# A change to a kernel

A Trainium2 kernel in Tile for eight cores. Each change is traced through the code before it is run; then its result is given, and at the end why.

## The inputs

From the reference program:

~~~python
kernel_name = 'mk_recurrent_d1_jaxref_r8_0b3c7f'
~~~

The reference program's inputs, by name, type and shape, before any split over the cores:

~~~text
L0_attn_hidden_states: bfloat16 [2, 1024, 512]
L0_attn_Wq: bfloat16 [4096, 512]
L0_attn_Wk: bfloat16 [1024, 512]
L0_attn_Wv: bfloat16 [1024, 512]
L0_attn_Wo: bfloat16 [512, 4096]
L0_attn_Wg: bfloat16 [4096, 512]
L0_attn_Win: bfloat16 [32, 512]
L0_attn_dt_bias: bfloat16 [32]
L0_attn_A_log_bias: bfloat16 [32]
L0_attn_gnorm_w: bfloat16 [128]
L0_ffn_gate: bfloat16 [8, 16]
L0_ffn_kernel: bfloat16 [512, 512]
L0_ffn_bias: bfloat16 [512]
L0_ffn_lora_A: bfloat16 [16, 32, 512]
L0_ffn_lora_B: bfloat16 [16, 512, 32]
L0_ffn_lora_A_shared: bfloat16 [32, 512]
L0_ffn_lora_B_shared: bfloat16 [512, 32]
~~~

## The kernel

This version passes the check below.

~~~python
import numpy as np
import ml_dtypes
from concourse import bass, mybir
BF = mybir.dt.bfloat16
F32 = mybir.dt.float32
F16 = mybir.dt.float16
ACT = mybir.ActivationFunctionType
ALU = mybir.AluOpType
ALL = ("core_a", "core_b", "hbm")
GROUPS = [list(range(8))]
def input_shard_spec():
    return {
        "L0_attn_Wq": (ALL, None),
        "L0_attn_Wk": (ALL, None),
        "L0_attn_Wv": (ALL, None),
        "L0_attn_Wg": (ALL, None),
        "L0_attn_Win": (ALL, None),
        "L0_attn_Wo": (None, ALL),
        "L0_attn_dt_bias": (ALL,),
        "L0_attn_A_log_bias": (ALL,),
        "L0_ffn_kernel": (None, ALL),
        "L0_ffn_bias": (ALL,),
        "L0_ffn_lora_B": (None, ALL, None),
        "L0_ffn_lora_B_shared": (ALL, None),
    }
def bf(a):
    return np.asarray(a, np.float32).astype(ml_dtypes.bfloat16)
def rope_tables():
    inv = 1.0 / 10000.0 ** (np.arange(0, 128, 2, dtype=np.float32) / 128)
    ang = np.arange(1024, dtype=np.float32)[:, None] * inv
    cos = np.concatenate([np.cos(ang)] * 2, -1).T
    sin = np.concatenate([-np.sin(ang), np.sin(ang)], -1).T
    return np.ascontiguousarray(cos), np.ascontiguousarray(sin)
def kernel(tc, ins, outs):
    from contextlib import ExitStack
    with ExitStack() as es:
        build(tc, {k: v for k, v in ins.items()}, outs[0], es)
PIECES = [(0, 4), (4, 4), (8, 4), (12, 2), (14, 1), (15, 1)]
def build(tc, ins, out, es):
    nc = tc.nc
    V, A, P, T, S = nc.vector, nc.scalar, nc.gpsimd, nc.tensor, nc.sync
    g = {k[3:]: v for k, v in ins.items()}
    x = g["attn_hidden_states"]
    pid = nc.sync.partition_id()
    ii = np.arange(128)
    cos_np, sin_np = rope_tables()
    c_id = nc.inline_tensor(bf(np.eye(128)), "c_id")
    c_tri = nc.inline_tensor((ii[:, None] <= ii[None, :]).astype(np.float32), "c_tri")
    c_trs = nc.inline_tensor((ii[:, None] > ii[None, :]).astype(np.float32), "c_trs")
    c_neg = nc.inline_tensor(bf(np.where(ii[:, None] > ii[None, :], -1e30, 0.0)), "c_neg")
    c_cos = nc.inline_tensor(cos_np, "c_cos")
    c_sin = nc.inline_tensor(sin_np, "c_sin")
    rr0 = np.zeros((128, 4, 128), np.float32)
    ll0 = np.zeros((128, 2, 128), np.float32)
    ll0[0:3] = 1.0
    for r in range(3, 23):
        rr0[r, (r - 3) % 4] = 1.0
    for r in range(1, 64):
        ll0[22 + r, 0, r] = 1.0
        ll0[22 + r, 1, 64 + r] = 1.0
        for half in range(2):
            rr0[22 + r, :, 64 * half : 64 * half + r] = -1e30
    ll0[86, 0, 64:] = 1.0
    rr0[86, :, 0:64] = -1e30
    c_rr = nc.inline_tensor(bf(rr0.reshape(128, 512)), "c_rr")
    c_ll = nc.inline_tensor(bf(ll0.reshape(128, 256)), "c_ll")
    sel = np.zeros((16, 4, 128), np.float32)
    for kt in range(4):
        for p in range(128):
            sel[4 * kt + p // 32, kt, p] = 1.0
    c_sel = nc.inline_tensor(bf(sel.reshape(16, 512)), "c_sel")
    dl = (ii[:, None] % 32 == np.arange(32)[None, :]).astype(np.float32)
    c_dl = nc.inline_tensor(bf(dl), "c_dl")
    const = es.enter_context(tc.tile_pool(name="const", bufs=1))
    work = es.enter_context(tc.tile_pool(name="work", bufs=2))
    ps = es.enter_context(tc.tile_pool(name="ps", bufs=1, space=bass.MemoryType.PSUM))
    dram = es.enter_context(tc.tile_pool(name="dram", bufs=1, space=bass.MemoryType.DRAM))
    def ct(shape, dt, name, tag=None, bufs=1):
        return const.tile(shape, dt, name=name, tag=tag or name, bufs=bufs)
    def wt(shape, dt, name, bufs=2):
        return work.tile(shape, dt, name=name, tag=name, bufs=bufs)
    def pt(tag, shape=(128, 512), dt=F32):
        if tag == "pa":
            rot[0] += 1
            tag = f"pa{rot[0] % 4}"
        return ps.tile(list(shape), dt, name=tag, tag=tag, bufs=1)
    rot = [0]
    early = ["pa", "pa", "psY", "pa", "pa"]
    turn = [0]
    def pe(shape=(128, 512), dt=F32):
        if not early:
            return pt("pa", shape, dt)
        turn[0] += 1
        return pt(early[turn[0] % len(early)], shape, dt)
    def load(eng, name, src, shape, dt=BF, tag=None, bufs=1):
        t = ct(shape, dt, name, tag, bufs)
        eng.dma_start(out=t[:], in_=src)
        return t
    ET = mybir.EngineType
    es.enter_context(tc.manual_schedule(engines={ET.PE, ET.Activation, ET.DVE, ET.Pool, ET.SP}))
    xt = ct([128, 2, 512], BF, "xt")
    for b in range(2):
        S.dma_start(out=xt[:, b, :], in_=x[b, bass.ds(pid * 128, 128), :])
    ident = load(A, "ident", c_id[:, :], [128, 128])
    win_n = load(A, "win_n", g["attn_Win"][:, :], [4, 512])
    al_b = load(A, "al_b", g["attn_A_log_bias"][None, :].broadcast_to((128, 4)), [128, 4])
    wk_n = load(A, "wk_n", g["attn_Wk"][:, :], [128, 512])
    dtb_b = load(A, "dtb_b", g["attn_dt_bias"][None, :].broadcast_to((128, 4)), [128, 4])
    wq_n = load(S, "wq_n", g["attn_Wq"].rearrange("(h p) k -> p h k", p=128), [128, 4, 512], tag="t4", bufs=4)
    cosT = ct([128, 1024], F32, "cosT")
    sinT = ct([128, 1024], F32, "sinT")
    S.dma_start(out=cosT[0:64, 0:512], in_=c_cos[0:64, 0:512])
    S.dma_start(out=sinT[0:64, 0:512], in_=c_sin[0:64, 0:512])
    wv_n = load(S, "wv_n", g["attn_Wv"][:, :], [128, 512])
    rrc = load(S, "rrc", c_rr[:, :].rearrange("r (h i) -> r h i", h=4), [128, 4, 128])
    llc = load(S, "llc", c_ll[:, :].rearrange("r (s j) -> r s j", s=2), [128, 2, 128])
    A.add_instruction(mybir.InstLoadActFuncSet(act_func_set_id=6, name=nc.get_next_instruction_name(), engine=ET.Activation))
    mhalf = ct([128, 4], F32, "mhalf")
    V.memset(mhalf[:], -0.5)
    ones_f = ct([128, 128], F32, "ones_f")
    V.memset(ones_f[:], 1.0)
    ones_b = ct([128, 1], BF, "ones_b")
    V.memset(ones_b[:], 1.0)
    LL = ct([128, 2, 16, 128], BF, "LL")
    RR = ct([128, 2, 4, 8, 128], BF, "RR")
    idh = ct([128, 128], F16, "idh")
    V.tensor_copy(out=idh[:], in_=ident[:])
    wqT = ct([128, 4, 512], BF, "wqT")
    wgT = ct([128, 4, 512], BF, "wgT")
    wkT = ct([128, 4, 128], BF, "wkT")
    wvT = ct([128, 4, 128], BF, "wvT")
    wiT = ct([128, 4, 4], BF, "wiT")
    woT = ct([128, 4, 512], BF, "woT")
    def tr_small(dst, src_w):
        tp = pt("pa", (128, 512), BF)
        for k in range(4):
            T.transpose(out=tp[:, k * 128 : (k + 1) * 128], in_=src_w[:, k * 128 : (k + 1) * 128], identity=ident[:])
        A.copy(out=dst[:].rearrange("p k d -> p (k d)"), in_=tp[:])
    def tr_big(dst, src_w, k, eng):
        tp = pe((128, 512), BF)
        for h in range(4):
            T.transpose(out=tp[:, h * 128 : (h + 1) * 128], in_=src_w[:, h, k * 128 : (k + 1) * 128], identity=ident[:])
        (A.copy if eng is A else V.tensor_copy)(out=dst[:, k, :], in_=tp[:])
    xna = [ct([128, 8, 4, 128], F16, f"xna{b}") for b in range(2)]
    mine = [ct([128, 4, 128], F16, f"mine{b}") for b in range(2)]
    st = ct([128, 2, 6], F32, "st")
    mv = ct([128, 2, 2], F32, "mv")
    rs = ct([128, 2], F32, "rs")
    xn = ct([128, 2, 512], F16, "xn")
    vr = ct([128, 2], F32, "vr")
    def var(b):
        V.bn_aggr(out=mv[:, b], in_=st[:, b])
        V.tensor_scalar(out=vr[:, b : b + 1], in0=mv[:, b, 1:2], scalar1=1e-5, scalar2=None, op0=ALU.add)
        P.tensor_tensor(out=rs[:, b : b + 1], in0=vr[:, b : b + 1], in1=mhalf[:, 0:1], op=ALU.pow)
    def norm(b):
        V.tensor_scalar(out=xn[:, b], in0=xt[:, b, :], scalar1=mv[:, b, 0:1], scalar2=rs[:, b : b + 1], op0=ALU.subtract, op1=ALU.mult)
        tp = pt("pa", (128, 512), F16)
        for k in range(4):
            T.transpose(out=tp[:, k * 128 : (k + 1) * 128], in_=xn[:, b, k * 128 : (k + 1) * 128], identity=idh[:])
        return tp
    def own(b, tp):
        V.tensor_copy(out=mine[b][:].rearrange("p k t -> p (k t)"), in_=tp[:])
    def spin(n):
        wp = pt("psY")
        for i in range(n):
            T.matmul(out=wp[:], lhsT=ident[:], rhs=wk_n[:], start=True, stop=True)
    with tc.collective(replica_groups=GROUPS, shared_outs=[t[:] for t in xna], sems=2) as cc:
        tp = pt("pa", (128, 4, 4), BF)
        for k in range(4):
            T.transpose(out=tp[:, k, :], in_=win_n[:, k * 128 : (k + 1) * 128], identity=ident[0:4, 0:4])
        A.copy(out=wiT[:], in_=tp[:])
        tr_small(wkT, wk_n)
        V.bn_stats(out=st[:, 0], in_=xt[:, 0, :])
        var(0)
        V.bn_stats(out=st[:, 1], in_=xt[:, 1, :])
        spin(4)
        tp0 = norm(0)
        var(1)
        own(0, tp0)
        expA = ct([128, 4], F32, "expA")
        A.activation(out=expA[:], in_=al_b[:], func=ACT.Exp)
        tr_big(wqT, wq_n, 0, A)
        own(1, norm(1))
        for b in range(2):
            inc = cc.remote_dma_broadcast_einops(xna[b][:], mine[b][:], remote_sem=cc.sems[b], repeat="R p k t -> S p R k t")
            cc.wait_inc(cc.sems[b], inc, acquire=[xna[b][:]])
    P.tensor_copy(out=cosT[64:128, 0:512], in_=cosT[0:64, 0:512])
    P.tensor_scalar(out=sinT[64:128, 0:512], in0=sinT[0:64, 0:512], scalar1=-1.0, scalar2=None, op0=ALU.mult)
    tri = ct([128, 128], F32, "tri")
    V.tensor_copy(out=tri[0:1, 0:1], in_=mine[1][0:1, 0, 0:1])
    S.dma_start(out=tri[:], in_=c_tri[:, :])
    trs = load(S, "trs", c_trs[:, :], [128, 128], F32)
    neg = load(S, "neg", c_neg[:, :], [128, 128])
    gate_t = load(S, "gate_t", g["ffn_gate"].rearrange("s n -> n s"), [16, 8])
    selc = load(S, "selc", c_sel[:, :], [16, 512])
    dlt = load(S, "dlt", c_dl[:, :], [128, 32])
    wg_n = load(S, "wg_n", g["attn_Wg"].rearrange("(h p) k -> p h k", p=128), [128, 4, 512], tag="t4", bufs=4)
    la = load(S, "la", g["ffn_lora_A"].rearrange("n r i -> (n r) i").rearrange("(t p) i -> p t i", p=128), [128, 4, 512], tag="t4", bufs=4)
    lb = load(S, "lb", g["ffn_lora_B"].rearrange("n o r -> o n r"), [64, 16, 32])
    gnw = load(S, "gnw", g["attn_gnorm_w"][:, None], [128, 1])
    wo_n = load(S, "wo_n", g["attn_Wo"].rearrange("(t p) k -> p t k", p=128), [128, 4, 512], tag="t4", bufs=4)
    las = load(S, "las", g["ffn_lora_A_shared"][:, :], [32, 512])
    lbs = load(S, "lbs", g["ffn_lora_B_shared"][:, :], [64, 32])
    kern = load(S, "kern", g["ffn_kernel"].rearrange("(t p) o -> p t o", p=128), [128, 4, 64])
    fb_b = load(S, "fb_b", g["ffn_bias"][None, :].broadcast_to((128, 64)), [128, 64])
    idf = ct([128, 128], F32, "idf")
    V.tensor_copy(out=idf[:], in_=ident[:])
    for k in range(1, 4):
        tr_big(wqT, wq_n, k, V if k == 2 else A)
    tr_small(wvT, wv_n)
    spin(5)
    A.copy(out=LL[:, 0], in_=llc[:, 0, :].unsqueeze(1).broadcast_to((128, 16, 128)))
    for b in range(2):
        V.tensor_copy(out=RR[:, b], in_=rrc[:].unsqueeze(2).broadcast_to((128, 4, 8, 128)))
    P.tensor_copy(out=LL[:, 1], in_=llc[:, 1, :].unsqueeze(1).broadcast_to((128, 16, 128)))
    kT = ct([128, 2, 1024], F16, "kT")
    ktm = ct([128, 2, 8, 128], BF, "ktm")
    vtm = ct([128, 2, 8, 128], BF, "vtm")
    fsl = ct([128, 2, 8, 64], F32, "fsl")
    qT, sg = {}, {}
    def proj(wT, n0, Q):
        b, q = divmod(Q, 2)
        pp = pe()
        for k in range(4):
            T.matmul(out=pp[:], lhsT=wT[:, k, n0 : n0 + 128], rhs=xna[b][:, 4 * q : 4 * q + 4, k, :], start=k == 0, stop=k == 3)
        return pp
    def rope(pp, cos, sin, dst):
        shape = list(pp.shape)
        held = {}
        def post():
            sw = wt([128, 512], F32, "sw", 3)
            flat = pp.rearrange("p n t -> p (n t)")
            A.copy(out=sw[0:64, :], in_=flat[64:128])
            A.copy(out=sw[64:128, :], in_=flat[0:64])
            m1 = wt([128, 512], F32, "m1", 3)
            swv = sw[:].rearrange("p (n t) -> p n t", n=shape[1])
            m1v = m1[:].rearrange("p (n t) -> p n t", n=shape[1])
            V.tensor_tensor(out=m1v, in0=pp, in1=cos.unsqueeze(1).broadcast_to(shape), op=ALU.mult)
            P.tensor_tensor(out=swv, in0=swv, in1=sin.unsqueeze(1).broadcast_to(shape), op=ALU.mult)
            held["x"] = (m1v, swv)
        def add(eng=V):
            m1v, swv = held["x"]
            eng.tensor_tensor(out=dst, in0=m1v, in1=swv, op=ALU.add)
        return post, add
    def do_v(Q):
        b, q = divmod(Q, 2)
        vp = pe((128, 4, 128))
        for j in range(4):
            for k in range(4):
                T.matmul(out=vp[:, j, :], lhsT=xna[b][:, 4 * q + j, k, :], rhs=wvT[:, k, :], start=k == 0, stop=k == 3)
        return (lambda: A.copy(out=vtm[:, b, 4 * q : 4 * q + 4, :], in_=vp[:])), None
    def do_k(Q):
        b, q = divmod(Q, 2)
        ts = slice(512 * q, 512 * q + 512)
        pp = proj(wkT, 0, Q)
        return rope(pp[:].unsqueeze(1), cosT[:, ts], sinT[:, ts], kT[:, b, ts].unsqueeze(1))
    def do_kt(Q):
        b, q = divmod(Q, 2)
        tp = pe((128, 512), F16)
        for j in range(4):
            c = 4 * q + j
            T.transpose(out=tp[:, j * 128 : (j + 1) * 128], in_=kT[:, b, c * 128 : (c + 1) * 128], identity=idh[:])
        return (lambda: A.copy(out=ktm[:, b, 4 * q : 4 * q + 4, :].rearrange("p c d -> p (c d)"), in_=tp[:])), None
    def proj_heads(wT, u):
        b, c = divmod(u, 8)
        pp = pe((128, 4, 128))
        for h in range(4):
            for k in range(4):
                T.matmul(out=pp[:, h, :], lhsT=wT[:, k, 128 * h : 128 * h + 128], rhs=xna[b][:, c, k, :], start=k == 0, stop=k == 3)
        return pp
    def do_q(u):
        c = u % 8
        qT[u] = ct([128, 4, 128], F16, f"qT{u}", tag="qT", bufs=4)
        ts = slice(128 * c, 128 * c + 128)
        return rope(proj_heads(wqT, u)[:], cosT[:, ts], sinT[:, ts], qT[u][:])
    def do_g(u):
        sg[u] = ct([128, 4, 128], BF, f"sg{u}", tag="sg", bufs=3)
        pp = proj_heads(wgT, u)
        def post():
            th = wt([128, 4, 128], BF, "th")
            A.activation(out=th[:], in_=pp[:], func=ACT.Tanh, scale=0.5)
            V.scalar_tensor_tensor(out=sg[u][:], in0=th[:], scalar=1.0, in1=pp[:], op0=ALU.add, op1=ALU.mult)
        return post, None
    def do_ffn(Q):
        b, q = divmod(Q, 2)
        fp = pt("pa", (128, 4, 64))
        for j in range(4):
            c = 4 * q + j
            for k in range(4):
                T.matmul(out=fp[:, j, :], lhsT=xna[b][:, c, k, :], rhs=weff[:, 4 * b + c // 2, k, :], start=k == 0, stop=k == 3)
        def post():
            fpre = wt([128, 4, 64], F32, "fpre", 1)
            V.tensor_tensor(out=fpre[:], in0=fp[:], in1=fb_b[:].unsqueeze(1).broadcast_to((128, 4, 64)), op=ALU.add)
            held["x"] = fpre
        def add():
            fpre = held["x"]
            fth = wt([128, 4, 64], F32, "fth", 1)
            A.activation(out=fth[:], in_=fpre[:], func=ACT.Tanh, scale=0.5)
            V.scalar_tensor_tensor(out=fsl[:, b, 4 * q : 4 * q + 4, :], in0=fth[:], scalar=1.0, in1=fpre[:], op0=ALU.add, op1=ALU.mult)
        held = {}
        return post, add
    state, Sm, qe, D, yps, ysqs, z1s, z2s, rstds, vws, parts, reds, fulls = ({} for _ in range(13))
    dt = ct([128, 2, 4, 8], F32, "dt")
    lnd = ct([128, 2, 4, 8], F32, "lnd")
    gg = ct([128, 2, 4, 8], F32, "gg")
    z = ct([128, 2, 4, 8], F32, "z")
    az = ct([128, 2, 4, 8], F32, "az")
    ggf = gg[:].rearrange("p b h c -> p (b h c)")
    rows = ct([64, 9, 128], BF, "rows")
    r1 = ct([64, 2, 128], F32, "r1")
    dr = dram.tile([9, 64, 128], BF, name="dr", tag="dr")
    egb = [ct([128, 4, 1024], BF, f"egb{b}") for b in range(2)]
    wj = ct([128, 2, 4, 8], F32, "wj")
    dec = ct([128, 2, 4, 8], F32, "dec")
    def do_dt(b):
        dtp = pt("psS", (128, 8, 4))
        for c in range(8):
            for k in range(4):
                T.matmul(out=dtp[:, c, :], lhsT=xna[b][:, c, k, :], rhs=wiT[:, k, :], start=k == 0, stop=k == 3)
        V.tensor_tensor(out=z[:, b], in0=dtp[:].rearrange("p c h -> p h c"), in1=dtb_b[:].unsqueeze(2).broadcast_to((128, 4, 8)), op=ALU.add)
    def chain0(b):
        V.scalar_tensor_tensor(out=az[:, b], in0=z[:, b], scalar=-1.0, in1=z[:, b], op0=ALU.mult, op1=ALU.max)
        A.activation(out=az[:, b], in_=az[:, b], func=ACT.Exp, scale=-1.0)
    def chain1(between):
        A.activation(out=az[:], in_=az[:], func=ACT.Ln, bias=1.0)
        V.scalar_tensor_tensor(out=dt[:], in0=z[:], scalar=0.0, in1=az[:], op0=ALU.max, op1=ALU.add)
        V.tensor_scalar(out=lnd[:], in0=dt[:], scalar1=1e-37, scalar2=None, op0=ALU.max)
        between()
        A.activation(out=lnd[:], in_=lnd[:], func=ACT.Ln)
        for b in range(2):
            V.scalar_tensor_tensor(out=gg[:, b], in0=dt[:, b], scalar=-1.0, in1=expA[:].unsqueeze(2).broadcast_to((128, 4, 8)), op0=ALU.mult, op1=ALU.mult)
    gps = []
    def chain2a():
        gp = pt("psS", (64, 2, 128))
        gps.append(gp)
        T.matmul(out=gp[:, 0, :], lhsT=ggf, rhs=tri[:], start=True, stop=True)
        T.matmul(out=gp[:, 1, :], lhsT=lnd[:].rearrange("p b h c -> p (b h c)"), rhs=idf[:], start=True, stop=True)
    def chain2b():
        gp = gps[0]
        V.tensor_copy(out=rows[:, 0, :], in_=gp[:, 0, :])
        V.tensor_tensor(out=r1[:, 0, :], in0=gp[:, 0, :], in1=rows[:, 0, :], op=ALU.subtract)
        V.tensor_copy(out=rows[:, 1, :], in_=r1[:, 0, :])
        V.tensor_tensor(out=rows[:, 2, :], in0=r1[:, 0, :], in1=rows[:, 1, :], op=ALU.subtract)
        V.tensor_copy(out=rows[:, 6, :], in_=gp[:, 1, :])
        V.tensor_tensor(out=rows[:, 7, :], in0=gp[:, 1, :], in1=rows[:, 6, :], op=ALU.subtract)
        V.tensor_scalar(out=rows[:, 3:6, :], in0=rows[:, 0:3, :], scalar1=-1.0, scalar2=None, op0=ALU.mult)
        S.dma_start(out=dr[0:8].rearrange("s r i -> r s i"), in_=rows[:, 0:8, :])
    def chain2c():
        A.activation(out=rows[:, 8, :], in_=gps[0][:, 0, :], func=ACT.Exp)
        S.dma_start(out=dr[8], in_=rows[:, 8, :])
        load_rows(0)
    def load_rows(b):
        rb = slice(32 * b, 32 * b + 32)
        S.dma_start(out=RR[0:3, b].rearrange("s h c i -> s (h c i)"), in_=dr[0:3, rb].rearrange("s r i -> s (r i)"))
        for half in range(2):
            S.dma_start(
                out=LL[3:23, half, 8 * b : 8 * b + 8].rearrange("r c i -> r (c i)"),
                in_=dr[3:8, rb].rearrange("s (h c) i -> s h (c i)", h=4),
            )
    def load_egb(Q):
        b, q = divmod(Q, 2)
        S.dma_start(
            out=egb[b][:, :, 512 * q : 512 * q + 512],
            in_=dr[8, 32 * b : 32 * b + 32].rearrange("(h c) i -> h (c i)", h=4)[:, 512 * q : 512 * q + 512].unsqueeze(0).broadcast_to((128, 4, 512)),
        )
    def chain3():
        sp = pt("pc", (128, 3, 64))
        T.matmul(out=sp[:, 0, :], lhsT=trs[:], rhs=ggf, start=True, stop=True)
        T.matmul(out=sp[:, 1, :], lhsT=ones_f[:], rhs=ggf, start=True, stop=True)
        T.matmul(out=sp[:, 2, :], lhsT=tri[:], rhs=ggf, start=True, stop=True)
        dp = pt("psD", (128, 4, 128))
        for h in range(4):
            T.matmul(out=dp[:, h, :], lhsT=gg[:, 0, h, 0:1].broadcast_to((128, 128)), rhs=tri[:], start=True, stop=False)
            T.matmul(out=dp[:, h, :], lhsT=ident[:], rhs=neg[:], start=False, stop=True)
        bias = ct([128, 4], F32, "bias")
        V.tensor_tensor(out=bias[:], in0=lnd[:, 0, :, 0], in1=sp[:, 2, 0:32:8], op=ALU.subtract)
        def post():
            D[0] = wt([128, 4, 128], BF, "D")
            for h in range(4):
                A.activation(out=D[0][:, h, :], in_=dp[:, h, :], func=ACT.Exp, bias=bias[:, h : h + 1])
            A.activation(out=wj[:].rearrange("p b h c -> p (b h c)"), in_=sp[:, 0, :], func=ACT.Exp)
            A.activation(out=dec[:].rearrange("p b h c -> p (b h c)"), in_=sp[:, 1, :], func=ACT.Exp)
        return post
    gnf = ct([128, 1], F32, "gnf")
    def do_woT(h):
        if h == 0:
            V.tensor_scalar(out=gnf[:], in0=gnw[:], scalar1=0.5, scalar2=None, op0=ALU.mult)
        tp = pt("pa", (128, 512), BF)
        for o in range(4):
            T.transpose(out=tp[:, o * 128 : (o + 1) * 128], in_=wo_n[:, o, h * 128 : (h + 1) * 128], identity=ident[:])
        if h % 2:
            V.tensor_scalar(out=woT[:, h, :], in0=tp[:], scalar1=gnf[:], scalar2=None, op0=ALU.mult)
        else:
            A.activation(out=woT[:, h, :], in_=tp[:], func=ACT.Copy, scale=gnf[:])
    gts = ct([128, 4, 8], BF, "gts")
    gm = ct([128, 4, 8, 32], BF, "gm")
    lbT = ct([128, 4, 64], BF, "lbT")
    lbsT = ct([32, 64], BF, "lbsT")
    ae = ct([128, 2, 512], BF, "ae")
    be = ct([128, 2, 64], BF, "be")
    base = ct([128, 4, 64], F32, "base")
    weff = ct([128, 8, 4, 64], BF, "weff")
    def ffn1():
        gtp = pt("pa", (128, 4, 8))
        for k in range(4):
            T.matmul(out=gtp[:, k, :], lhsT=selc[:, k * 128 : (k + 1) * 128], rhs=gate_t[:], start=True, stop=True)
        V.tensor_copy(out=gts[:], in_=gtp[:])
        for k in range(4):
            P.tensor_tensor(
                out=gm[:, k], in0=gts[:, k, :].unsqueeze(2).broadcast_to((128, 8, 32)),
                in1=dlt[:].unsqueeze(1).broadcast_to((128, 8, 32)), op=ALU.mult,
            )
    def ffn1b():
        tp = pt("pa", (128, 4, 64), BF)
        for k in range(4):
            T.transpose(out=tp[:, k, :], in_=lb[:].rearrange("o n r -> o (n r)")[:, k * 128 : (k + 1) * 128], identity=ident[0:64, 0:64])
        A.copy(out=lbT[:], in_=tp[:])
        tp = pt("pa", (32, 64), BF)
        T.transpose(out=tp[:], in_=lbs[:], identity=ident[0:64, 0:64])
        A.copy(out=lbsT[:], in_=tp[:])
    def ffn2(m):
        if m < 2:
            pp = pt("pa")
            for k in range(4):
                T.matmul(out=pp[:], lhsT=gm[:, k, 4 * m : 4 * m + 4, :].rearrange("p s r -> p (s r)"), rhs=la[:, k, :], start=k == 0, stop=k == 3)
            A.copy(out=ae[:, m, :], in_=pp[:])
            pp = pt("pa", (128, 64))
            for k in range(4):
                T.matmul(out=pp[:], lhsT=gm[:, k, 4 * m : 4 * m + 4, :].rearrange("p s r -> p (s r)"), rhs=lbT[:, k, :], start=k == 0, stop=k == 3)
            V.tensor_copy(out=be[:, m, :], in_=pp[:])
            return
        pp = pt("pa", (128, 4, 64))
        for k in range(4):
            T.matmul(out=pp[:, k, :], lhsT=las[:, k * 128 : (k + 1) * 128], rhs=lbsT[:], start=True, stop=True)
        V.tensor_tensor(out=base[:], in0=pp[:], in1=kern[:], op=ALU.add)
    def ffn3(s):
        pp = pt("pa", (128, 4, 64))
        r0 = 32 * (s % 4)
        for k in range(4):
            T.matmul(
                out=pp[:, k, :], lhsT=ae[r0 : r0 + 32, s // 4, k * 128 : (k + 1) * 128],
                rhs=be[r0 : r0 + 32, s // 4, :], start=True, stop=True, tile_position=(r0, 0),
            )
        V.tensor_tensor(out=weff[:, s], in0=pp[:], in1=base[:], op=ALU.add)
    def place(u):
        b, c = divmod(u, 8)
        Q, j = divmod(u, 4)
        return b, c, Q, slice(c * 128, (c + 1) * 128), slice(j * 128, (j + 1) * 128)
    def do_d(u):
        b, c, Q, cs, js = place(u)
        dp = pt("psD")
        for half in range(2):
            T.matmul(
                out=dp[:].rearrange("p (s h i) -> p s h i", s=2, h=4)[:, half], lhsT=LL[:, half, u, :],
                rhs=RR[:, b, :, c, 64 * half : 64 * half + 64], start=True, stop=True,
            )
        dps[u] = dp
    dps, sps = {}, {}
    def do_dexp(u):
        dp = dps[u]
        D[u] = wt([128, 4, 128], BF, "D")
        A.activation(
            out=D[u][:].rearrange("p h (s i) -> p s h i", s=2), in_=dp[:].rearrange("p (s h i) -> p s h i", s=2, h=4), func=ACT.Exp
        )
    def do_s(u):
        b, c, Q, cs, js = place(u)
        sp_ = pt("psS")
        T.matmul(out=sp_[:], lhsT=kT[:, b, cs], rhs=qT[u][:], start=True, stop=True)
        sps[u] = sp_
    def do_sm(u):
        sp_ = sps[u]
        Sm[u] = wt([128, 4, 128], BF, "Sm")
        V.tensor_tensor(out=Sm[u][:].rearrange("p h i -> p (h i)"), in0=sp_[:], in1=D[u][:].rearrange("p h i -> p (h i)"), op=ALU.mult)
    def do_qe(u):
        b, c, Q, cs, js = place(u)
        if c > 0:
            qe[u] = wt([128, 4, 128], BF, "qe")
            V.tensor_tensor(out=qe[u][:], in0=qT[u][:], in1=egb[b][:, :, cs], op=ALU.mult)
    def do_y(u):
        b, c, Q, cs, js = place(u)
        yp = yps[u] = pt("psY", (128, 4, 128))
        for h in range(4):
            T.matmul(out=yp[:, h, :], lhsT=vtm[:, b, c, :], rhs=Sm[u][:, h, :], start=True, stop=c == 0)
            if c > 0:
                T.matmul(out=yp[:, h, :], lhsT=state[b, c][:, h, :], rhs=qe[u][:, h, :], start=False, stop=True)
        ysqs[u] = wt([128, 4, 128], BF, "ysq")
        A.activation(out=ysqs[u][:], in_=yp[:], func=ACT.Square)
    def do_z1(u):
        b, c, Q, cs, js = place(u)
        yp = yps[u]
        z1s[u] = wt([128, 4, 128], BF, "z1")
        V.tensor_tensor(out=z1s[u][:], in0=yp[:], in1=sg[u][:], op=ALU.mult)
    def do_vw(u):
        b, c, Q, cs, js = place(u)
        if c < 7:
            vws[u] = wt([128, 4, 128], BF, "vw")
            if u == 0:
                P.tensor_tensor(
                    out=vws[u][:], in0=vtm[:, b, c, :].unsqueeze(1).broadcast_to((128, 4, 128)),
                    in1=wj[:, b, :, c].unsqueeze(2).broadcast_to((128, 4, 128)), op=ALU.mult,
                )
                return
            for h in range(4):
                A.activation(out=vws[u][:, h, :], in_=vtm[:, b, c, :], func=ACT.Copy, scale=wj[:, b, h, c : c + 1])
    sds = {}
    def do_sd(u):
        b, c, Q, cs, js = place(u)
        if 0 < c < 7:
            sds[u] = wt([128, 4, 128], F32, "sd", 2)
            P.tensor_tensor(out=sds[u][:], in0=state[b, c][:], in1=dec[:, b, :, c].unsqueeze(2).broadcast_to((128, 4, 128)), op=ALU.mult)
    cps = {}
    def do_cs(u):
        b, c, Q, cs, js = place(u)
        if c == 7:
            return
        cps[u] = pt("pc", (128, 4, 128))
        T.matmul(out=cps[u][:].rearrange("p h e -> p (h e)"), lhsT=ktm[:, b, c, :], rhs=vws[u][:].rearrange("p h e -> p (h e)"), start=True, stop=True)
    def do_state(u):
        b, c, Q, cs, js = place(u)
        if c == 7:
            return
        new = state[b, c + 1] = wt([128, 4, 128], BF, "state")
        if c == 0:
            A.copy(out=new[:], in_=cps[u][:])
        else:
            V.tensor_tensor(out=new[:], in0=cps[u][:], in1=sds[u][:], op=ALU.add)
    def do_ssq(u):
        ssp = pt("psS", (128, 4))
        for h in range(4):
            T.matmul(out=ssp[:, h : h + 1], lhsT=ysqs[u][:, h, :], rhs=ones_b[:], start=True, stop=True)
        ms = wt([128, 4], F32, "ms")
        V.tensor_scalar(out=ms[:], in0=ssp[:], scalar1=1.0 / 128, scalar2=1e-5, op0=ALU.mult, op1=ALU.add)
        rstds[u] = wt([128, 4], BF, "rstd")
        P.tensor_tensor(out=rstds[u][:], in0=ms[:], in1=mhalf[:], op=ALU.pow)
    def do_rb(u):
        rb = pt("pa", (128, 4, 128))
        for h in range(4):
            T.matmul(out=rb[:, h, :], lhsT=rstds[u][:, h : h + 1].broadcast_to((128, 128)), rhs=ident[:], start=True, stop=True)
        z2s[u] = wt([128, 4, 128], BF, "z2")
        V.tensor_tensor(out=z2s[u][:], in0=rb[:], in1=z1s[u][:], op=ALU.mult)
    def do_wo(u):
        op_ = pt("pa")
        for h in range(4):
            T.matmul(out=op_[:], lhsT=z2s[u][:, h, :], rhs=woT[:, h, :], start=h == 0, stop=h == 3)
        for i, (u0, n) in enumerate(PIECES):
            if u0 <= u < u0 + n:
                if u == u0:
                    parts[i] = ct([128, n, 512], BF, f"part{i}", tag="t4" if n == 4 else f"part{i}", bufs=4 if n == 4 else 1)
                A.copy(out=parts[i][:, u - u0, :], in_=op_[:])
    def open_cc(i, gathers):
        u0, n = PIECES[i]
        reds[i] = wt([128, n, 64], BF, "red", 3)
        for p in gathers:
            big = PIECES[p][1] == 4
            fulls[p] = ct([128, 8, PIECES[p][1], 64], BF, f"full{p}", tag="full" if big else f"full{p}", bufs=2 if big else 1)
        cm = tc.collective(
            replica_groups=GROUPS, shared_outs=[reds[i][:]] + [fulls[p][:] for p in gathers],
            shared_ins=[parts[i][:]], sems=1 + len(gathers),
        )
        cc = cm.__enter__()
        inc = cc.remote_dma_broadcast_einops(
            reds[i][:], parts[i][:], remote_sem=cc.sems[0], reduce="R p u (S f) -> S p u f", op=ALU.add,
        )
        cc.wait_inc(cc.sems[0], inc, acquire=[reds[i][:]], acquire_for_writing=[parts[i][:]])
        return cm, cc
    def do_fin(i):
        u0, n = PIECES[i]
        b, c = divmod(u0, 8)
        t1 = wt([128, n, 64], F32, "t1", 1)
        V.scalar_tensor_tensor(out=t1[:], in0=reds[i][:], scalar=0.5, in1=fsl[:, b, c : c + n, :], op0=ALU.mult, op1=ALU.mult)
        fins[i] = wt([128, n, 64], BF, "fin", 2)
        V.tensor_tensor(out=fins[i][:], in0=t1[:], in1=xres[b][:, c : c + n, :], op=ALU.add)
    def do_ag(cc, i, sem):
        do_fin(i)
        inc = cc.remote_dma_broadcast_einops(fulls[i][:], fins[i][:], remote_sem=cc.sems[sem], repeat="R p u f -> S p R u f")
        cc.wait_inc(cc.sems[sem], inc, acquire=[fulls[i][:]])
    def close_cc(cm):
        cm.__exit__(None, None, None)
    fins = {}
    def do_out(i):
        u0, n = PIECES[i]
        b, c = divmod(u0, 8)
        for u in range(n):
            S.dma_start(
                out=out[b, (c + u) * 128 : (c + u + 1) * 128, :].rearrange("p (r f) -> p r f", r=8),
                in_=fulls[i][:, :, u, :],
            )
    last = {u0 + n - 1: i for i, (u0, n) in enumerate(PIECES)}
    def nothing():
        pass
    def slot_a(u):
        return do_q(u + 2) if u + 2 < 16 else (nothing, None)
    def slot_b(u):
        return do_g(u + 1) if u + 1 < 16 else (nothing, None)
    def slot_c(u):
        Q, j = divmod(u, 4)
        if Q < 3 and j:
            return (do_k, do_v, do_kt)[j - 1](Q + 1)
        if u in (4, 8, 12):
            return do_ffn(Q - 1)
        if u == 13:
            return do_ffn(3)
        return nothing, None
    late = []
    do_dt(0)
    chain0(0)
    kpost, kadd = do_k(0)
    kpost()
    do_dt(1)
    chain0(1)
    q0post, q0add = do_q(0)
    vpost, _ = do_v(0)
    ffn1()
    chain1(vpost)
    kadd()
    q0post()
    chain2a()
    d0post = chain3()
    chain2b()
    q0add()
    ktpost, _ = do_kt(0)
    d0post()
    chain2c()
    for k in range(2):
        tr_big(wgT, wg_n, k, V)
    early.clear()
    do_s(0)
    q1post, q1add = do_q(1)
    do_sm(0)
    V.tensor_tensor(out=wj[:], in0=wj[:], in1=dt[:], op=ALU.mult)
    do_vw(0)
    ktpost()
    for k in range(2, 4):
        tr_big(wgT, wg_n, k, V)
    q1post()
    q1add(P)
    def rest():
        load_egb(0)
        load_rows(1)
        load_egb(1)
        S.dma_start(out=cosT[:, 512:1024], in_=c_cos[:, 512:1024])
        S.dma_start(out=sinT[:, 512:1024], in_=c_sin[:, 512:1024])
        for b in range(2):
            S.dma_start(out=xres[b][:], in_=x[b].rearrange("(c p) k -> p c k", p=128)[:, :, bass.ds(pid * 64, 64)])
        load_egb(2)
        load_egb(3)
    xres = [ct([128, 8, 64], BF, f"xres{b}") for b in range(2)]
    for u in range(16):
        Q, j = divmod(u, 4)
        more = u < 15
        do_y(u)
        do_cs(u)
        if u == 0:
            rest()
            do_g(0)[0]()
        if u < 13:
            post_a, add_a = slot_a(u)
            do_state(u)
            do_z1(u)
            do_ssq(u)
        else:
            post_a, add_a = slot_a(u)
            do_ssq(u)
            do_z1(u)
            do_state(u)
        for add in late:
            add()
        late = []
        if more:
            do_d(u + 1)
        post_a()
        if more:
            do_sd(u + 1)
            do_dexp(u + 1)
            do_vw(u + 1)
            do_qe(u + 1)
        post_b, add_b = slot_c(u)
        if more:
            do_s(u + 1)
        if more:
            do_sm(u + 1)
        post_b()
        if add_a:
            add_a(P)
        if u > 0:
            do_wo(u - 1)
        post_c, add_c = slot_b(u)
        do_rb(u)
        post_c()
        late = [a for a in (add_b, add_c) if a]
        if u == 0:
            do_woT(0)
            do_woT(1)
            ffn1b()
            ffn2(0)
            do_woT(2)
            do_woT(3)
        if u == 1:
            ffn2(1)
            ffn2(2)
        if u in (2, 3, 5, 6, 9, 10):
            ffn3({2: 0, 3: 1, 5: 2, 6: 3, 9: 4, 10: 5}[u])
        if u == 11:
            ffn3(6)
            ffn3(7)
        if u - 1 in last and last[u - 1] < 3:
            cm, cc = open_cc(last[u - 1], [last[u - 1]])
        if u - 2 in last and last[u - 2] < 3:
            i = last[u - 2]
            do_ag(cc, i, 1)
            close_cc(cm)
            do_out(i)
        if u == 14:
            cm, cc = open_cc(3, [])
            close_cc(cm)
    cm, cc = open_cc(4, [3])
    do_wo(15)
    do_ag(cc, 3, 1)
    close_cc(cm)
    do_out(3)
    cm, cc = open_cc(5, [4, 5])
    do_ag(cc, 4, 1)
    do_out(4)
    do_ag(cc, 5, 2)
    close_cc(cm)
    do_out(5)
~~~

## The check

Each version is built for the chip and then run in the instruction-level simulator with its race detector on. The run must end, and the outputs must be finite and agree with the reference within bounds. A version can fail by a data race, a semaphore race, a deadlock, NaN or inf, wrong values, a read of memory that it has not written, or a refusal by the build. The simulator fills memory that was never written with NaN and refuses most reads of bytes that still belong to an earlier tile. Tile gives a tile its slot at its first write; tiles of one tag take their slots in the order in which the code first writes them, while other ready work may be reordered; a deadlock over slots is found when the kernel is built. The race detector takes semaphore waits and drains, with what follows from them, as order. Queue order serves between TensorE's matmuls and transposes, except in the row-tile case below; on another engine it does not order a compute instruction's write after an earlier compute instruction's read, whatever the distance. It also counts as data races, when nothing orders them, two engines on one PSUM bank and 32-partition quadrant, reads included; two matmuls from different row tiles of one tiling mode into one bank and quadrant; and two Pool instructions in which different Q7 cores both read or both write the same 16 partitions, the cores being counted from each operand's start partition. A wait on an engine's compute instruction covers its earlier compute instructions. Most reads of SBUF or PSUM bytes last written under another tensor's name are refused, padding included.

## Change 1, to the kernel above

~~~diff
--- before.py
+++ after.py
@@ -85,13 +85,6 @@
             tag = f"pa{rot[0] % 4}"
         return ps.tile(list(shape), dt, name=tag, tag=tag, bufs=1)
     rot = [0]
-    early = ["pa", "pa", "psY", "pa", "pa"]
-    turn = [0]
-    def pe(shape=(128, 512), dt=F32):
-        if not early:
-            return pt("pa", shape, dt)
-        turn[0] += 1
-        return pt(early[turn[0] % len(early)], shape, dt)
     def load(eng, name, src, shape, dt=BF, tag=None, bufs=1):
         t = ct(shape, dt, name, tag, bufs)
         eng.dma_start(out=t[:], in_=src)
@@ -112,6 +105,9 @@
     S.dma_start(out=cosT[0:64, 0:512], in_=c_cos[0:64, 0:512])
     S.dma_start(out=sinT[0:64, 0:512], in_=c_sin[0:64, 0:512])
     wv_n = load(S, "wv_n", g["attn_Wv"][:, :], [128, 512])
+    tri = load(S, "tri", c_tri[:, :], [128, 128], F32)
+    trs = load(S, "trs", c_trs[:, :], [128, 128], F32)
+    neg = load(S, "neg", c_neg[:, :], [128, 128])
     rrc = load(S, "rrc", c_rr[:, :].rearrange("r (h i) -> r h i", h=4), [128, 4, 128])
     llc = load(S, "llc", c_ll[:, :].rearrange("r (s j) -> r s j", s=2), [128, 2, 128])
     A.add_instruction(mybir.InstLoadActFuncSet(act_func_set_id=6, name=nc.get_next_instruction_name(), engine=ET.Activation))
@@ -137,7 +133,7 @@
             T.transpose(out=tp[:, k * 128 : (k + 1) * 128], in_=src_w[:, k * 128 : (k + 1) * 128], identity=ident[:])
         A.copy(out=dst[:].rearrange("p k d -> p (k d)"), in_=tp[:])
     def tr_big(dst, src_w, k, eng):
-        tp = pe((128, 512), BF)
+        tp = pt("pa", (128, 512), BF)
         for h in range(4):
             T.transpose(out=tp[:, h * 128 : (h + 1) * 128], in_=src_w[:, h, k * 128 : (k + 1) * 128], identity=ident[:])
         (A.copy if eng is A else V.tensor_copy)(out=dst[:, k, :], in_=tp[:])
@@ -186,23 +182,9 @@
             cc.wait_inc(cc.sems[b], inc, acquire=[xna[b][:]])
     P.tensor_copy(out=cosT[64:128, 0:512], in_=cosT[0:64, 0:512])
     P.tensor_scalar(out=sinT[64:128, 0:512], in0=sinT[0:64, 0:512], scalar1=-1.0, scalar2=None, op0=ALU.mult)
-    tri = ct([128, 128], F32, "tri")
-    V.tensor_copy(out=tri[0:1, 0:1], in_=mine[1][0:1, 0, 0:1])
-    S.dma_start(out=tri[:], in_=c_tri[:, :])
-    trs = load(S, "trs", c_trs[:, :], [128, 128], F32)
-    neg = load(S, "neg", c_neg[:, :], [128, 128])
-    gate_t = load(S, "gate_t", g["ffn_gate"].rearrange("s n -> n s"), [16, 8])
-    selc = load(S, "selc", c_sel[:, :], [16, 512])
-    dlt = load(S, "dlt", c_dl[:, :], [128, 32])
-    wg_n = load(S, "wg_n", g["attn_Wg"].rearrange("(h p) k -> p h k", p=128), [128, 4, 512], tag="t4", bufs=4)
-    la = load(S, "la", g["ffn_lora_A"].rearrange("n r i -> (n r) i").rearrange("(t p) i -> p t i", p=128), [128, 4, 512], tag="t4", bufs=4)
-    lb = load(S, "lb", g["ffn_lora_B"].rearrange("n o r -> o n r"), [64, 16, 32])
-    gnw = load(S, "gnw", g["attn_gnorm_w"][:, None], [128, 1])
-    wo_n = load(S, "wo_n", g["attn_Wo"].rearrange("(t p) k -> p t k", p=128), [128, 4, 512], tag="t4", bufs=4)
-    las = load(S, "las", g["ffn_lora_A_shared"][:, :], [32, 512])
-    lbs = load(S, "lbs", g["ffn_lora_B_shared"][:, :], [64, 32])
-    kern = load(S, "kern", g["ffn_kernel"].rearrange("(t p) o -> p t o", p=128), [128, 4, 64])
-    fb_b = load(S, "fb_b", g["ffn_bias"][None, :].broadcast_to((128, 64)), [128, 64])
+    wg_n = ct([128, 4, 512], BF, "wg_n", tag="t4", bufs=4)
+    V.tensor_copy(out=wg_n[0:1, 0, 0:1], in_=mine[1][0:1, 0, 0:1])
+    S.dma_start(out=wg_n[:], in_=g["attn_Wg"].rearrange("(h p) k -> p h k", p=128))
     idf = ct([128, 128], F32, "idf")
     V.tensor_copy(out=idf[:], in_=ident[:])
     for k in range(1, 4):
@@ -220,31 +202,32 @@
     qT, sg = {}, {}
     def proj(wT, n0, Q):
         b, q = divmod(Q, 2)
-        pp = pe()
+        pp = pt("pa")
         for k in range(4):
             T.matmul(out=pp[:], lhsT=wT[:, k, n0 : n0 + 128], rhs=xna[b][:, 4 * q : 4 * q + 4, k, :], start=k == 0, stop=k == 3)
         return pp
     def rope(pp, cos, sin, dst):
         shape = list(pp.shape)
         held = {}
-        def post():
+        def post(between=lambda: None, eng=P):
             sw = wt([128, 512], F32, "sw", 3)
             flat = pp.rearrange("p n t -> p (n t)")
             A.copy(out=sw[0:64, :], in_=flat[64:128])
+            between()
             A.copy(out=sw[64:128, :], in_=flat[0:64])
             m1 = wt([128, 512], F32, "m1", 3)
             swv = sw[:].rearrange("p (n t) -> p n t", n=shape[1])
             m1v = m1[:].rearrange("p (n t) -> p n t", n=shape[1])
             V.tensor_tensor(out=m1v, in0=pp, in1=cos.unsqueeze(1).broadcast_to(shape), op=ALU.mult)
-            P.tensor_tensor(out=swv, in0=swv, in1=sin.unsqueeze(1).broadcast_to(shape), op=ALU.mult)
+            eng.tensor_tensor(out=swv, in0=swv, in1=sin.unsqueeze(1).broadcast_to(shape), op=ALU.mult)
             held["x"] = (m1v, swv)
-        def add(eng=V):
+        def add(eng=V, t0=0, t1=shape[2]):
             m1v, swv = held["x"]
-            eng.tensor_tensor(out=dst, in0=m1v, in1=swv, op=ALU.add)
+            eng.tensor_tensor(out=dst[:, :, t0:t1], in0=m1v[:, :, t0:t1], in1=swv[:, :, t0:t1], op=ALU.add)
         return post, add
     def do_v(Q):
         b, q = divmod(Q, 2)
-        vp = pe((128, 4, 128))
+        vp = pt("pa", (128, 4, 128))
         for j in range(4):
             for k in range(4):
                 T.matmul(out=vp[:, j, :], lhsT=xna[b][:, 4 * q + j, k, :], rhs=wvT[:, k, :], start=k == 0, stop=k == 3)
@@ -256,14 +239,14 @@
         return rope(pp[:].unsqueeze(1), cosT[:, ts], sinT[:, ts], kT[:, b, ts].unsqueeze(1))
     def do_kt(Q):
         b, q = divmod(Q, 2)
-        tp = pe((128, 512), F16)
+        tp = pt("pa", (128, 512), F16)
         for j in range(4):
             c = 4 * q + j
             T.transpose(out=tp[:, j * 128 : (j + 1) * 128], in_=kT[:, b, c * 128 : (c + 1) * 128], identity=idh[:])
         return (lambda: A.copy(out=ktm[:, b, 4 * q : 4 * q + 4, :].rearrange("p c d -> p (c d)"), in_=tp[:])), None
     def proj_heads(wT, u):
         b, c = divmod(u, 8)
-        pp = pe((128, 4, 128))
+        pp = pt("pa", (128, 4, 128))
         for h in range(4):
             for k in range(4):
                 T.matmul(out=pp[:, h, :], lhsT=wT[:, k, 128 * h : 128 * h + 128], rhs=xna[b][:, c, k, :], start=k == 0, stop=k == 3)
@@ -305,15 +288,14 @@
     gg = ct([128, 2, 4, 8], F32, "gg")
     z = ct([128, 2, 4, 8], F32, "z")
     az = ct([128, 2, 4, 8], F32, "az")
-    ggf = gg[:].rearrange("p b h c -> p (b h c)")
-    rows = ct([64, 9, 128], BF, "rows")
-    r1 = ct([64, 2, 128], F32, "r1")
+    ggf = gg[:].rearrange("p b h c -> p b (h c)")
+    rows = [ct([32, 9, 128], BF, f"rows{b}", tag="rows") for b in range(2)]
     dr = dram.tile([9, 64, 128], BF, name="dr", tag="dr")
     egb = [ct([128, 4, 1024], BF, f"egb{b}") for b in range(2)]
     wj = ct([128, 2, 4, 8], F32, "wj")
     dec = ct([128, 2, 4, 8], F32, "dec")
     def do_dt(b):
-        dtp = pt("psS", (128, 8, 4))
+        dtp = pt("psS" if b == 0 else "pa", (128, 8, 4))
         for c in range(8):
             for k in range(4):
                 T.matmul(out=dtp[:, c, :], lhsT=xna[b][:, c, k, :], rhs=wiT[:, k, :], start=k == 0, stop=k == 3)
@@ -321,34 +303,32 @@
     def chain0(b):
         V.scalar_tensor_tensor(out=az[:, b], in0=z[:, b], scalar=-1.0, in1=z[:, b], op0=ALU.mult, op1=ALU.max)
         A.activation(out=az[:, b], in_=az[:, b], func=ACT.Exp, scale=-1.0)
-    def chain1(between):
-        A.activation(out=az[:], in_=az[:], func=ACT.Ln, bias=1.0)
-        V.scalar_tensor_tensor(out=dt[:], in0=z[:], scalar=0.0, in1=az[:], op0=ALU.max, op1=ALU.add)
-        V.tensor_scalar(out=lnd[:], in0=dt[:], scalar1=1e-37, scalar2=None, op0=ALU.max)
-        between()
-        A.activation(out=lnd[:], in_=lnd[:], func=ACT.Ln)
-        for b in range(2):
-            V.scalar_tensor_tensor(out=gg[:, b], in0=dt[:, b], scalar=-1.0, in1=expA[:].unsqueeze(2).broadcast_to((128, 4, 8)), op0=ALU.mult, op1=ALU.mult)
-    gps = []
-    def chain2a():
-        gp = pt("psS", (64, 2, 128))
-        gps.append(gp)
-        T.matmul(out=gp[:, 0, :], lhsT=ggf, rhs=tri[:], start=True, stop=True)
-        T.matmul(out=gp[:, 1, :], lhsT=lnd[:].rearrange("p b h c -> p (b h c)"), rhs=idf[:], start=True, stop=True)
-    def chain2b():
-        gp = gps[0]
-        V.tensor_copy(out=rows[:, 0, :], in_=gp[:, 0, :])
-        V.tensor_tensor(out=r1[:, 0, :], in0=gp[:, 0, :], in1=rows[:, 0, :], op=ALU.subtract)
-        V.tensor_copy(out=rows[:, 1, :], in_=r1[:, 0, :])
-        V.tensor_tensor(out=rows[:, 2, :], in0=r1[:, 0, :], in1=rows[:, 1, :], op=ALU.subtract)
-        V.tensor_copy(out=rows[:, 6, :], in_=gp[:, 1, :])
-        V.tensor_tensor(out=rows[:, 7, :], in0=gp[:, 1, :], in1=rows[:, 6, :], op=ALU.subtract)
-        V.tensor_scalar(out=rows[:, 3:6, :], in0=rows[:, 0:3, :], scalar1=-1.0, scalar2=None, op0=ALU.mult)
-        S.dma_start(out=dr[0:8].rearrange("s r i -> r s i"), in_=rows[:, 0:8, :])
-    def chain2c():
-        A.activation(out=rows[:, 8, :], in_=gps[0][:, 0, :], func=ACT.Exp)
-        S.dma_start(out=dr[8], in_=rows[:, 8, :])
-        load_rows(0)
+    def chain1a(b):
+        A.activation(out=az[:, b], in_=az[:, b], func=ACT.Ln, bias=1.0)
+        V.scalar_tensor_tensor(out=dt[:, b], in0=z[:, b], scalar=0.0, in1=az[:, b], op0=ALU.max, op1=ALU.add)
+        V.tensor_scalar(out=lnd[:, b], in0=dt[:, b], scalar1=1e-37, scalar2=None, op0=ALU.max)
+        V.scalar_tensor_tensor(out=gg[:, b], in0=dt[:, b], scalar=-1.0, in1=expA[:].unsqueeze(2).broadcast_to((128, 4, 8)), op0=ALU.mult, op1=ALU.mult)
+    def chain1b(b):
+        A.activation(out=lnd[:, b], in_=lnd[:, b], func=ACT.Ln)
+    gps, sdp = {}, {}
+    def chain2a(b, tag):
+        gp = gps[b] = pt(tag, (32, 2, 128))
+        T.matmul(out=gp[:, 0, :], lhsT=ggf[:, b], rhs=tri[:], start=True, stop=True)
+        T.matmul(out=gp[:, 1, :], lhsT=lnd[:, b].rearrange("p h c -> p (h c)"), rhs=idf[:], start=True, stop=True)
+    def chain2b(b):
+        gp, rw = gps[b], rows[b]
+        r1 = wt([32, 128], F32, "r1", 1)
+        V.tensor_copy(out=rw[:, 0, :], in_=gp[:, 0, :])
+        V.tensor_tensor(out=r1[:], in0=gp[:, 0, :], in1=rw[:, 0, :], op=ALU.subtract)
+        V.tensor_copy(out=rw[:, 1, :], in_=r1[:])
+        V.tensor_tensor(out=rw[:, 2, :], in0=r1[:], in1=rw[:, 1, :], op=ALU.subtract)
+        V.tensor_copy(out=rw[:, 6, :], in_=gp[:, 1, :])
+        V.tensor_tensor(out=rw[:, 7, :], in0=gp[:, 1, :], in1=rw[:, 6, :], op=ALU.subtract)
+        V.tensor_scalar(out=rw[:, 3:6, :], in0=rw[:, 0:3, :], scalar1=-1.0, scalar2=None, op0=ALU.mult)
+        S.dma_start(out=dr[0:8, 32 * b : 32 * b + 32].rearrange("s r i -> r s i"), in_=rw[:, 0:8, :])
+    def chain2c(b):
+        A.activation(out=rows[b][:, 8, :], in_=gps[b][:, 0, :], func=ACT.Exp)
+        S.dma_start(out=dr[8, 32 * b : 32 * b + 32], in_=rows[b][:, 8, :])
     def load_rows(b):
         rb = slice(32 * b, 32 * b + 32)
         S.dma_start(out=RR[0:3, b].rearrange("s h c i -> s (h c i)"), in_=dr[0:3, rb].rearrange("s r i -> s (r i)"))
@@ -363,11 +343,18 @@
             out=egb[b][:, :, 512 * q : 512 * q + 512],
             in_=dr[8, 32 * b : 32 * b + 32].rearrange("(h c) i -> h (c i)", h=4)[:, 512 * q : 512 * q + 512].unsqueeze(0).broadcast_to((128, 4, 512)),
         )
-    def chain3():
-        sp = pt("pc", (128, 3, 64))
-        T.matmul(out=sp[:, 0, :], lhsT=trs[:], rhs=ggf, start=True, stop=True)
-        T.matmul(out=sp[:, 1, :], lhsT=ones_f[:], rhs=ggf, start=True, stop=True)
-        T.matmul(out=sp[:, 2, :], lhsT=tri[:], rhs=ggf, start=True, stop=True)
+    def chain3a(b, tag):
+        sp = sdp[b] = pt(tag, (128, 3, 32))
+        T.matmul(out=sp[:, 0, :], lhsT=trs[:], rhs=ggf[:, b], start=True, stop=True)
+        T.matmul(out=sp[:, 1, :], lhsT=ones_f[:], rhs=ggf[:, b], start=True, stop=True)
+    def chain3b(b):
+        sp = sdp[b]
+        A.activation(out=wj[:, b].rearrange("p h c -> p (h c)"), in_=sp[:, 0, :], func=ACT.Exp)
+        A.activation(out=dec[:, b].rearrange("p h c -> p (h c)"), in_=sp[:, 1, :], func=ACT.Exp)
+        V.tensor_tensor(out=wj[:, b], in0=wj[:, b], in1=dt[:, b], op=ALU.mult)
+    def first_d():
+        sp = sdp[0]
+        T.matmul(out=sp[:, 2, :], lhsT=tri[:], rhs=ggf[:, 0], start=True, stop=True)
         dp = pt("psD", (128, 4, 128))
         for h in range(4):
             T.matmul(out=dp[:, h, :], lhsT=gg[:, 0, h, 0:1].broadcast_to((128, 128)), rhs=tri[:], start=True, stop=False)
@@ -378,8 +365,6 @@
             D[0] = wt([128, 4, 128], BF, "D")
             for h in range(4):
                 A.activation(out=D[0][:, h, :], in_=dp[:, h, :], func=ACT.Exp, bias=bias[:, h : h + 1])
-            A.activation(out=wj[:].rearrange("p b h c -> p (b h c)"), in_=sp[:, 0, :], func=ACT.Exp)
-            A.activation(out=dec[:].rearrange("p b h c -> p (b h c)"), in_=sp[:, 1, :], func=ACT.Exp)
         return post
     gnf = ct([128, 1], F32, "gnf")
     def do_woT(h):
@@ -605,45 +590,51 @@
     do_dt(0)
     chain0(0)
     kpost, kadd = do_k(0)
-    kpost()
+    chain1a(0)
+    kpost(lambda: chain1b(0))
+    q0post, q0add = do_q(0)
+    chain2a(0, "psY")
+    chain3a(0, "pc")
+    d0post = first_d()
+    q0post(eng=V)
+    kadd(V, 0, 128)
+    kadd(P, 128, 512)
+    q0add()
+    d0post()
+    vpost, _ = do_v(0)
+    chain2b(0)
+    do_s(0)
+    ktpost, _ = do_kt(0)
+    chain3b(0)
+    chain2c(0)
+    vpost()
+    do_vw(0)
     do_dt(1)
     chain0(1)
-    q0post, q0add = do_q(0)
-    vpost, _ = do_v(0)
-    ffn1()
-    chain1(vpost)
-    kadd()
-    q0post()
-    chain2a()
-    d0post = chain3()
-    chain2b()
-    q0add()
-    ktpost, _ = do_kt(0)
-    d0post()
-    chain2c()
-    for k in range(2):
-        tr_big(wgT, wg_n, k, V)
-    early.clear()
-    do_s(0)
+    do_sm(0)
+    chain1a(1)
+    chain1b(1)
+    ktpost()
     q1post, q1add = do_q(1)
-    do_sm(0)
-    V.tensor_tensor(out=wj[:], in0=wj[:], in1=dt[:], op=ALU.mult)
-    do_vw(0)
-    ktpost()
-    for k in range(2, 4):
-        tr_big(wgT, wg_n, k, V)
-    q1post()
-    q1add(P)
+    gate_t = load(S, "gate_t", g["ffn_gate"].rearrange("s n -> n s"), [16, 8])
+    selc = load(S, "selc", c_sel[:, :], [16, 512])
+    dlt = load(S, "dlt", c_dl[:, :], [128, 32])
+    la = load(S, "la", g["ffn_lora_A"].rearrange("n r i -> (n r) i").rearrange("(t p) i -> p t i", p=128), [128, 4, 512], tag="t4", bufs=4)
+    load_rows(0)
+    gnw = load(S, "gnw", g["attn_gnorm_w"][:, None], [128, 1])
+    wo_n = load(S, "wo_n", g["attn_Wo"].rearrange("(t p) k -> p t k", p=128), [128, 4, 512], tag="t4", bufs=4)
+    lb = load(S, "lb", g["ffn_lora_B"].rearrange("n o r -> o n r"), [64, 16, 32])
+    las = load(S, "las", g["ffn_lora_A_shared"][:, :], [32, 512])
+    lbs = load(S, "lbs", g["ffn_lora_B_shared"][:, :], [64, 32])
+    kern = load(S, "kern", g["ffn_kernel"].rearrange("(t p) o -> p t o", p=128), [128, 4, 64])
+    fb_b = load(S, "fb_b", g["ffn_bias"][None, :].broadcast_to((128, 64)), [128, 64])
     def rest():
         load_egb(0)
-        load_rows(1)
         load_egb(1)
         S.dma_start(out=cosT[:, 512:1024], in_=c_cos[:, 512:1024])
         S.dma_start(out=sinT[:, 512:1024], in_=c_sin[:, 512:1024])
         for b in range(2):
             S.dma_start(out=xres[b][:], in_=x[b].rearrange("(c p) k -> p c k", p=128)[:, :, bass.ds(pid * 64, 64)])
-        load_egb(2)
-        load_egb(3)
     xres = [ct([128, 8, 64], BF, f"xres{b}") for b in range(2)]
     for u in range(16):
         Q, j = divmod(u, 4)
@@ -652,6 +643,10 @@
         do_cs(u)
         if u == 0:
             rest()
+            q1post()
+            for k in range(4):
+                tr_big(wgT, wg_n, k, V if k % 2 else A)
+            q1add(P)
             do_g(0)[0]()
         if u < 13:
             post_a, add_a = slot_a(u)
@@ -689,15 +684,27 @@
         post_c()
         late = [a for a in (add_b, add_c) if a]
         if u == 0:
+            ffn1()
             do_woT(0)
             do_woT(1)
-            ffn1b()
-            ffn2(0)
             do_woT(2)
             do_woT(3)
         if u == 1:
+            ffn1b()
+            ffn2(0)
+        if u == 2:
+            ffn2(2)
+            chain2a(1, "pa")
+            chain2b(1)
+            chain2c(1)
+            load_rows(1)
+            load_egb(2)
+            load_egb(3)
+        if u == 3:
+            chain3a(1, "pa")
+            chain3b(1)
+        if u == 5:
             ffn2(1)
-            ffn2(2)
         if u in (2, 3, 5, 6, 9, 10):
             ffn3({2: 0, 3: 1, 5: 2, 6: 3, 9: 4, 10: 5}[u])
         if u == 11:
~~~

### Trace

1. Hunks in order.
- `early`, `turn`, `pe` go; all their users now call `pt("pa")`.
- `tri`, `trs`, `neg` load early on SP, each under its own tag.
- `wg_n` takes over the gating one-element V write; the other late weight loads leave this place.
- `rope`: `post(between, eng)` and `add(eng, t0, t1)`.
- `ggf` becomes [128, 2, 32]; `rows` becomes two [32, 9, 128] tiles in one slot; `r1` becomes a work tile.
- `do_dt(1)` moves from `psS` to `pa`.
- chain1, 2 and 3 are split per batch; `first_d` is cut out.
- The prologue is reordered; the loads move after `do_q(1)`; `rest()` loses the batch 1 loads.
- u=0 gains `q1post` and the `wgT` transposes; ffn1, ffn1b and ffn2 spread over u=0..5; batch 1's chain runs at u=2 and 3.

2. Names. Is `pe(` or `early` still used? `tr_big`, `proj`, `do_v`, `do_kt` and `proj_heads` are all edited, and `early.clear()` is deleted. `gate_t`, `selc`, `dlt`, `la`, `gnw`, `wo_n`, `lb`, `las`, `lbs`, `kern` and `fb_b` are closure names bound before the u loop. Their first callers are `ffn1` and `do_woT` (u=0), `ffn1b` and `ffn2` (u=1, 2) and `do_ffn` (u=4). Every name is bound in time.

3. The `pa` rotation under program order. Can a PE write wait for a reader queued behind it? Before the main part the count is 9: win, wkT, norm0, wq0, norm1, three wq, wvT. Then k0=10 (pa2), q0=11 (pa3), v0=12 (pa0), kt0=13 (pa1), dt1=14 (pa2), q1=15 (pa3).
- dt1 on pa2 needs `kpost`, which is issued earlier.
- q1 on pa3 needs `q0post`, also earlier.
- At u=0, `q1post` comes first, then wg 16..19 on pa0, pa1, pa2, pa3. Their earlier readers `vpost`, `ktpost`, dt1's V add and `q1post` are all issued before.
- `do_g(0)`=20 is evacuated at once; q2=21 is read by `post_a`; g1=22 and rb=23 are read before ffn1=24.
- In a middle trip (u=2) no tile is held across four allocations: `slot_b`, then rb, then `post_c`. `chain2a(1,"pa")` is read by `chain2b(1)` and `chain2c(1)` with no allocation between. `chain3a(1)` and `chain3b(1)` at u=3 are alike. No cycle appears.

4. Fixed banks.
- `psY`: `gps[0]` is last read in `chain2c(0)`, before `do_y(0)`.
- `pc`: `sdp[0]` is last read in `chain3b(0)`, before `do_cs(0)`.
- `psS`: dt0 is read by V, then `do_s(0)`, then `do_sm(0)`, then `do_ssq(0)`.
- `psD`: `d0post` precedes `do_d(1)`.

The tags are eight: four `pa`, `psY`, `psS`, `pc`, `psD`. V and ACT both read `gps[0]` and `sdp[0]`. The Trainium skill says two engines on one bank and quadrant collide even for reads; these are accesses within one tensor, where Tile serializes a same-bank pair of engines. That closes the conflict.

5. PSUM accumulation. `sp[:, 2]` is written with `start=True` after columns 0 and 1. The skill's PSUM page says that flag clears bits over the bank, not data, and nothing accumulates onto columns 0 or 1 later. `dp` keeps its adjacent start/continue pairs per h.

6. `rows` with one slot. rows0 is written by `chain2b(0)` and `chain2c(0)` and read by two DMAs. rows1's first write is in `chain2b(1)` at u=2, after both readers are issued, so the release can arrive. Rows 0, 1, 2, 6 and 7 are written, 3:6 follow, then 0:8 is read; row 8 is written by ACT before its DMA. `r1` is written whole, [32, 128], before its reads.

7. The DRAM scratch. `dr[0:8, 0:32]` as "r s i" is [32, 8, 128], equal to `rw[:, 0:8, :]`. `load_rows(0)` reads `dr[0:3, 0:32]` and `dr[3:8, 0:32]`; `load_egb(0)` and `load_egb(1)` read `dr[8, 0:32]`. All are written by the batch 0 chain earlier. Rows 32:64 are written at u=2, then `load_rows(1)`, `load_egb(2)` and `load_egb(3)` follow. The first consumers are `do_d(8)` at u=7 and `do_qe(9)` at u=8. The DMA into `LL[3:23, half, 8:16]` at u=2 shares no bytes with PE reads at u<8.

8. Chain values. `chain1a(0)` writes dt, lnd and gg for batch 0; `chain1b(0)` takes the Ln inside `kpost`, before `chain2a(0)` and the bias. `sp[:, 2, 0:32:8]` picks h*8, c=0 of the (h c) layout, which is right. wj for batch 0 is scaled by dt in `chain3b(0)`, before `do_vw(0)`. Batch 1's wj and dec exist by u=3. Arithmetic is unchanged.

9. rope. Does `kadd` in two parts leave a hole? V writes kT columns 0:128 and Pool 128:512; `do_s(0)` reads 0:128 and `do_kt(0)` all four blocks. `dst` is [128, 1, 512], so the third-axis slice is legal. `q0post(eng=V)` multiplies SBUF by SBUF, both from partition 0. `sw` and `m1` have three slots: k0, q0, q1; q2 takes the first again after both `kadd` parts. The added Pool instruction starts at partition 0, so each core stays on its own partitions.

10. Tag `t4`, four slots: wq_n, wg_n, la, wo_n; then part0 (u=1), part1 (u=5), part2 (u=9). `la` is now read until `ffn2(1)` at u=5, after part1's first write there. wq_n is free for part0, and wg_n (last read at u=0) for part1. part2 at u=9 follows la's last read. It does not deadlock.

11. FFN order. gm at u=0; lbT and `ffn2(0)` at u=1; base at u=2 before `ffn3(0)`; ae and be index 1 at u=5 before `ffn3(4)` at u=9. weff 0,1 are ready for u=4, 2,3 for u=8, 4,5 for u=12, and 6,7 (u=11) for u=13.

12. Early and gated reads. `tri`, `trs` and `neg` are loaded whole before use. The one-element write to `wg_n` overlaps its full DMA, so the DMA is ordered after it. SBUF use shrinks: 1 KiB of `r1` in const becomes 512 bytes in work.

13. No fault is found. The riskiest new access is the shared `rows` slot with batch 1's late chain; it is closed by `chain2b(1)` coming at u=2, after rows0's DMAs and well before `do_d(8)`. The forecast is a pass.

Verdict before the run: it passes the check (chance of passing: 86 in 100).

### Result

The version passed the check.

## Why change 1 passed

A near version deadlocked:

~~~text
concourse.bass_interp.DeadlockException: Deadlock detected!
Tile pa3_551 (needed by I-552, InstMatmult from kernel.py::138) is waiting for a slot of tag 'pa3' (without tag= or offset=, a tile's tag is its name) of pool 'ps' (bufs=1); all of that tag's slots are held by pa3_474.
If the tiles on a line above must be live at the same time, raise bufs= for their tag or give some of them another tag.
Core 0, ins I-553, InstMatmult from kernel.py::138 deadlocked waiting for instruction I-552, InstMatmult from kernel.py::138 to start in instruction I-553
[cut]
~~~

From that version to this one:

~~~diff
--- before.py
+++ after.py
@@ -644,7 +644,7 @@
         if u == 0:
             rest()
+            q1post()
             for k in range(4):
                 tr_big(wgT, wg_n, k, V if k % 2 else A)
-            q1post()
             q1add(P)
             do_g(0)[0]()
~~~

The tightest place is the order at u == 0: `q1post()` stands before the four `tr_big(wgT, wg_n, k, V if k % 2 else A)` calls.

`pt` counts `rot` and uses four one-slot tags. Nine tiles come before the main part. Then k0 is 10 (pa2), q0 11 (pa3), v0 12 (pa0), kt0 13 (pa1), `do_dt(1)` 14 (pa2) and `do_q(1)` 15 (pa3). The `wgT` tiles are 16 to 19, so k = 3 asks for pa3, which q1 holds until the reads in `q1post` are done: two ACT copies and V's `m1v` multiply.

In the near version those reads stood after the loop. The k = 3 transposes wait for pa3; its evacuation, `V.tensor_copy`, waits for the transposes; the V multiply that would free pa3 stands behind that copy on V. Under `manual_schedule`, which names PE, Activation, DVE, Pool and SP, each engine likely keeps the written order, so the ring closes. The message fits: pa3_551 waits for a slot held by pa3_474, likely the k = 3 tile and q1's. The one-slot rule comes from the code's `bufs=1` and the message.

With `q1post()` first, V's multiply precedes its wait. The passing run confirms this in the simulator only.

On a chip. No chip run of this version is shown, and a pass in the simulator leaves that open.

The trace in hindsight. Step 3 decided it. It counted q1=15 on pa3 and wg 16 to 19 on pa0, pa1, pa2, pa3, and closed the risk with "`q1post` comes first". The recount gives the same slots, and the near version's message shows pa3 as the tag that breaks when that order is reversed. Step 13 names the shared `rows` slot as riskiest, while the near run shows the pa3 order to be a place where one moved line deadlocks; the pass settles the `rows` slot and the `t4` reuse as well. One clause of step 7 is off by one if its u counts trips, as elsewhere in that step: `do_d(8)`, written in trip u=7, already reads `LL[:, half, 8]`, so only trips before 7 share no bytes with that DMA; the read depends on the DMA written at u=2, so nothing turns on it. Step 3's cycle argument rests on engines keeping the written order, which the printed code suggests through `manual_schedule` but does not spell out.

To carry over. When a change gathers PSUM users onto a rotation of one-slot tags under a manual schedule, number the allocations and check that each tile's readers are written before the allocation that reuses its tag, and before any instruction on the reader's engine that waits for that allocation.
